# A change to a kernel

A Trainium2 kernel in raw Bass. Each change is traced through the code before it is run; then its result is given, and at the end why.

## The inputs

The reference program's inputs, by name, type and shape:

~~~text
x: float32 [4, 256, 256]
fside_BxSxS_0: float32 [4, 256, 256]
cond_512: float32 [4, 64]
L0_cond_w: float32 [256]
L0_cond_u: float32 [256]
L0_ffn_router: float32 [256, 8]
L0_ffn_w_up_gate: float32 [8, 256, 352]
L0_ffn_w_down: float32 [8, 176, 256]
L0_ffn_shared_w_up_gate: float32 [256, 1408]
L0_ffn_shared_w_down: float32 [704, 256]
L1_cond_w: float32 [256]
L1_cond_u: float32 [256]
L1_ffn_W_up: float32 [256, 256]
L1_ffn_W_down: float32 [256, 256]
L1_ffn_W_gate: float32 [8, 256]
L1_ffn_W_expert: float32 [256, 256]
~~~

## The kernel

This version passes the check below. Parts that the changes do not touch are left out, as marked.

~~~python
from contextlib import ExitStack
import concourse.bass as bass
from concourse import mybir
F32 = mybir.dt.float32
BF16 = mybir.dt.bfloat16
U32 = mybir.dt.uint32
ALU = mybir.AluOpType
ACT = mybir.ActivationFunctionType
AX = mybir.AxisListType
P = 128
B, T, C = 4, 256, 256
CH = C // P
NT = B * T // P
TB = T // P
E, CAP = 8, 320
I, J = 176, 704
IA = 112
IB = I - IA
JC = J // P
JR = J - JC * P
SLOTS = E * CAP
SLOT_TILES = (CAP + P - 1) // P
EXP30 = 10686474581524.463
ROUNDS = ((0, 2), (2, 3), (3, 4))
NCHUNK = JC + 1
L1W = CH * (3 * C + E)
SPLIT = 1
TURN_AT = (6, 9, 14)
ROUTE_AT = (6, 9, 14)
RANK_AT = (8, 11, 15)
PLACE_AT = (7, 10, 14)
FETCH_AT = 23
STEPS = 6
STEPS0 = (6, 0, 0, 3, 1, 0, 1, 1, 0, 2, 2, 1, 1, 0, 0, 0, 0, 0, 0)
STEPS1 = (0, 0, 0, 0, 0, 0, 0, 0, 0, 0, 0, 0, 0, 0, 1, 0, 0, 2, 0, 1, 1, 1, 0, 3, 0, 2, 1, 4, 1, 0, 0, 1, 0, 2, 0)
DOWN_BEHIND = (8, 13, 18)
TAKE_BEHIND = (10, 16, 17)
GATE_AT = (0, 5)
SPREAD = {0: 1, 1: 4, 10: 5, 11: 5, 14: 5, 15: 8}
H0_ON_VECTOR = (0, 3)
def adaln_ffn(nc, x_cm, x_tm, k_cm, cond, wu, router, sup, sdn, mup, mdn, l1w, out):
    slots_in = nc.dram_tensor("slots_in", (SLOTS, C), F32).ap()
    slots_out = nc.dram_tensor("slots_out", (SLOTS, C), F32).ap()
    with ExitStack() as ctx:
        def sb(name, shape, dt=F32):
            return ctx.enter_context(nc.sbuf_tensor(name, shape, dt))
        def sem(name):
            return ctx.enter_context(nc.semaphore(name))
        def sems(name, n):
            return [sem(f"{name}{i}") for i in range(n)]
        k = sb("k", [P, B, CH, T])
# ... lines 52 to 69 left out
        rise = sb("rise", [P, 2, B, CH])
        gain = sb("gain", [P, 2, B, CH])
        turn = sb("turn", [P, CH, P + E])
        sup_s = sb("sup_s", [P, CH * 2 * J])
        sdn_s = sb("sdn_s", [P, NCHUNK, C])
        mup_s = sb("mup_s", [P, E, CH, 2 * I])
        mdn_s = sb("mdn_s", [IA, E, 2, C])
        ident = sb("ident", [P, P])
        before = sb("before", [P, P], BF16)
        ones = sb("ones", [P, P], BF16)
        iota_e = sb("iota_e", [P, E])
        gate_a = sb("gate_a", [P, 2, CAP])
        hid = sb("hid", [P, 2, NCHUNK, T])
        buf = sb("buf", [P, 2, 5, C])
        bufT = sb("bufT", [P, 2, CH, 2 * CAP])
        hidm = sb("hidm", [IA, 2, 2, SLOT_TILES * P])
        outb = sb("outb", [P, 2, 3, C])
        zero = outb[:].rearrange("p k r d -> p (k r d)")[:, 0:512]
        got = ek[:].rearrange("p b c t -> p (b c t)").rearrange("p (k n d) -> p k n d", k=2, n=TB * 2)
        got2 = ekv[:].rearrange("p b c t -> p (b c t)").rearrange("p (k n d) -> p k n d", k=2, n=TB * 2)
        h1, hid1 = (hid[:, i, 0:2 * CH].rearrange("p (k c) t -> p k c t", k=2) for i in range(2))
        l1_s = htok[:].rearrange("p n d -> p (n d)")[:, 0:L1W]
        lg = sb("lg", [P, NT, E])
        top8 = sb("top8", [P, NT, 8])
# ... lines 94 to 111 left out
        rw = sb("rw", [P, B, 3, TB])
        def bank(name):
            return ctx.enter_context(nc.psum_tensor(name, [P, 512], F32))
        hb = [bank(f"hb{i}") for i in range(3)] + [bank("dk")]
        dn = [bank(f"dn{i}") for i in range(2)]
        tp = [bank(f"tp{i}") for i in range(2)]
        decay = hb[3][:, 0:2 * B * CH].rearrange("p (l b c) -> p l b c", l=2, b=B)
        shared = [("shared", b, j) for b in range(B) for j in range(NCHUNK)]
        chunks = shared[:(B - 1) * NCHUNK + SPLIT]
        nearly = len(chunks)
        chunks += [("expert", e, j) for e in range(E) for j in range(2)]
        nlate = len(chunks)
        chunks += shared[nearly:]
        nchunks = len(chunks)
        chunk_banks, unit = [], 0
        for kind, _, j in chunks:
            n = 2 if kind == "expert" and j == 0 else 1
            chunk_banks.append([(unit + i) % 3 for i in range(n)])
            unit += n
# ... lines 131 to 139 left out
        def chunk_before(c):
            need = 0
            for b_ in chunk_banks[c]:
                last = max((i for i in range(c) if b_ in chunk_banks[i]), default=-1)
                need = max(need, last + 1)
            return need
# ... lines 146 to 148 left out
        ld_mup, ld_mdn = sems("ld_mup", E // 2), sem("ld_mdn")
# ... lines 150 to 152 left out
        padded = sem("padded")
# ... lines 154 to 182 left out
        silu_ready = sem("silu_ready")
        hid_ready = sem("hid_ready")
        sh_ready = sem("sh_ready")
        sh_taken = sem("sh_taken")
        scattered = sem("scattered")
        ld_head = sems("ld_head", E // 2)
        ld_buf = sems("ld_buf", E // 2)
        btp_ready = sem("btp_ready")
        bufT_ready = sem("bufT_ready")
        mo_ready = sem("mo_ready")
        mo_taken = sem("mo_taken")
        written = sems("written", 2)
        q1_ready = sem("q1_ready")
        gathered = sems("gathered", B)
        x1_ready = sem("x1_ready")
        x1T_ready = sem("x1T_ready")
        tanh1_done = sem("tanh1_done")
        h1_gated = sem("h1_gated")
# ... lines 201 to 206 left out
        ex_taken = sem("ex_taken")
        ex_added = sem("ex_added")
        y_ready = sem("y_ready")
        y_done = sem("y_done")
        stored = sem("stored")
        block = ctx.enter_context(nc.Block())
        def got_of(b, j, i):
            g = got if b < 2 else got2
            return g[:, j, (b % 2) * TB + i]
        def store_expert(sp, e):
            sp.wait_ge(mo_taken, 2 * (e + 1))
            rows = slots_out[e * CAP:(e + 1) * CAP]
            sp.dma_start(rows[0:2 * P].rearrange("(r p) d -> p r d", p=P), outb[:, e % 2, 0:2]).then_inc(written[e % 2], 16)
            sp.dma_start(rows[2 * P:CAP], outb[0:CAP - 2 * P, e % 2, 2]).then_inc(written[e % 2], 16)
        @block.sync
        def _(sp):
            sp.dma_start(wu_s[:], wu).then_inc(ld_small, 16)
            sp.dma_start(cond_s[:], cond.unsqueeze(0).to_broadcast([P, B, 64])).then_inc(ld_cond, 16)
            sp.dma_start(k[:, 0], k_cm[:, 0]).then_inc(ld_k[0], 16)
            sp.dma_start(xc[:, 0], x_cm[:, 0]).then_inc(ld_x[0], 16)
            sp.dma_start(turn[:, 0, P:], router[:, 0]).then_inc(ld_router, 16)
            sp.dma_start(turn[:, 1, 0:E], router[:, 1]).then_inc(ld_router, 16)
            for b in range(1, B):
                sp.dma_start(k[:, b], k_cm[:, b]).then_inc(ld_k[b], 16)
            sp.dma_start(xc[:, 1], x_cm[:, 1]).then_inc(ld_x[1], 16)
            for i, (a, z) in enumerate(((0, 1024), (1024, 2048), (2048, 2 * CH * J))):
                sp.dma_start(sup_s[:, a:z], sup[:, a:z]).then_inc(ld_sup[i], 16)
            sp.dma_start(xc[:, 2], x_cm[:, 2]).then_inc(ld_x[2], 16)
            sp.dma_start(sdn_s[:, 0:JC], sdn[0:JC * P].rearrange("(j p) d -> p j d", p=P)).then_inc(ld_sdn, 16)
            sp.dma_start(sdn_s[0:JR, JC], sdn[JC * P:J]).then_inc(ld_sdn, 16)
            sp.dma_start(xc[:, 3], x_cm[:, 3]).then_inc(ld_x[3], 16)
            sp.dma_start(xt[:], x_tm).then_inc(ld_xt, 16)
            sp.wait_ge(consts, 1)
            for i in range(10):
                sp.dma_start(slots_in[i * 256:(i + 1) * 256].rearrange("(p r) d -> p (r d)", r=2),
                             zero).then_inc(zeroed, 16)
            def load_mup(q):
                sp.dma_start(mup_s[:, 2 * q:2 * q + 2], mup[:, 2 * q:2 * q + 2]).then_inc(ld_mup[q], 16)
            load_mup(0)
            sp.dma_start(mdn_s[:, :, 0], mdn[:, 0:IA].rearrange("e i d -> i e d")).then_inc(ld_mdn, 16)
            sp.dma_start(mdn_s[0:IB, :, 1], mdn[:, IA:I].rearrange("e i d -> i e d")).then_inc(ld_mdn, 16)
            for q in range(1, E // 2):
                load_mup(q)
            def load_pair(q):
                if q >= 2:
                    sp.wait_ge(btp_ready, 3 * (q - 1))
                rows = slots_in[q * 2 * CAP:(q + 1) * 2 * CAP].rearrange("(r p) d -> p r d", p=P)
                sp.dma_start(buf[:, q % 2, 0:2], rows[:, 0:2]).then_inc(ld_head[q], 16)
                sp.dma_start(buf[:, q % 2, 2:], rows[:, 2:]).then_inc(ld_buf[q], 16)
            sp.wait_ge(scattered, 16 * 2 * NT)
            load_pair(0)
            load_pair(1)
            sp.dma_start(l1_s, l1w).then_inc(ld_l1, 16)
            for q in range(E // 2):
                if q + 2 < E // 2:
                    load_pair(q + 2)
                store_expert(sp, 2 * q)
                store_expert(sp, 2 * q + 1)
            for n in range(NT):
                sp.wait_ge(y_done, n + 1)
                sp.dma_start(out[n * P:(n + 1) * P], xt[:, n]).then_inc(stored, 16)
            sp.wait_ge(stored, 16 * NT)
        @block.gpsimd
        def _(pool):
            nc.gpsimd.memset(zero, 0.0).then_inc(consts, 1)
            nc.gpsimd.memset(ident[:], 0.0).then_inc(consts, 1)
            nc.gpsimd.memset(ones[:], 1.0).then_inc(consts, 1)
            for e in range(E):
                nc.gpsimd.memset(iota_e[:, e:e + 1], float(e)).then_inc(consts, 1)
            pool.wait_ge(consts, 3 + E)
            nc.gpsimd.affine_select(out=ident[:], in_=ident[:], compare_op=ALU.not_equal, fill=1.0, base=0,
                                    pattern=[[-1, P]], channel_multiplier=1).then_inc(consts, 1)
# ... lines 279 to 284 left out
            def values(b):
                pool.wait_ge(ek_capped, b + 1)
                nc.gpsimd.tensor_tensor(ekv[:, b], ek[:, b], k[:, b], ALU.mult).then_inc(ekv_ready, 1)
            def bonus(l, b):
                n = l * B + b
                pool.wait_ge(capped, n + 1)
                if 2 <= n < B + 2:
                    pool.wait_ge(q0_ready[n - 2], 1)
                elif n >= B + 2:
                    pool.wait_ge(q1_ready, n - 1 - B)
                nc.gpsimd.tensor_tensor(euv[:, n % 2], euk[:, l, b], k[:, b], ALU.mult).then_inc(euv_ready, 1)
            def numerator(l, b):
                n = l * B + b
                pool.wait_ge(euv_ready, n + 1)
                pool.wait_ge(bwd_done, 4 * (n + 1))
                nc.gpsimd.tensor_tensor(euv[:, n % 2], euv[:, n % 2], nf[:], ALU.add).then_inc(num_ready[n], 1)
            def gate_h0(b):
                pool.wait_ge(num_ready[b], 1)
                pool.wait_ge(den_ready, CH * (b + 1))
                nc.gpsimd.tensor_tensor(euv[:, b % 2], euv[:, b % 2], euk[:, 0, b], ALU.mult).then_inc(q0_ready[b], 1)
                pool.wait_ge(q0_ready[b], 1)
                pool.wait_ge(gate_ready, b + 1)
                nc.gpsimd.tensor_tensor(xc[:, b], xc[:, b], euv[:, b % 2], ALU.mult).then_inc(h0_ready[b], 1)
            def scatter(n):
                for j in range(2):
                    nc.gpsimd.indirect_dma_start(
                        out=slots_in, out_offset=bass.IndirectOffsetOnAxis(ap=put_at[:, j, n:n + 1], axis=0),
                        in_=htok[:, n], in_offset=None, bounds_check=SLOTS - 1, oob_is_err=False).then_inc(scattered, 16)
            spread = [0]
            def scatter_behind(step):
                while spread[0] < SPREAD.get(step, 0):
                    for r, (b0, b1) in enumerate(ROUNDS):
                        if spread[0] == b0 * TB:
                            if r == 0:
                                pool.wait_ge(zeroed, 160)
                            pool.wait_ge(put_ready, r + 1)
                            pool.wait_ge(htok_ready, b1 * TB)
                    scatter(spread[0])
                    spread[0] += 1
            values(0)
            bonus(0, 0)
            values(1)
            pads = (hid[JR:P, :, JC], sdn_s[JR:P, JC], hidm[IB:IA, :, 1], mdn_s[IB:IA, :, 1], hidm[0:IB, :, 1, CAP:], hidm[:, :, 0, CAP:])
            pool.wait_ge(ekv_ready, 2)
            for i, pad in enumerate(pads):
                nc.gpsimd.memset(pad, 0.0).then_inc(padded, 1)
                pool.wait_ge(padded, i + 1)
            for b in range(B):
                if b not in H0_ON_VECTOR:
# ... lines 334 to 341 left out
                    values(b + 2)
                    scatter_behind(4 * b + 3)
            scatter_behind(4 * B - 1)
            for b in range(B):
                bonus(1, b)
                numerator(1, b)
            pool.wait_ge(written[0], 32 * (E // 2))
            pool.wait_ge(written[1], 32 * (E // 2))
            pool.wait_ge(q1_ready, B)
            pool.wait_ge(routed, 1)
            for b in range(B):
                for i in range(TB):
                    for j in range(2):
                        nc.gpsimd.indirect_dma_start(
                            out=got_of(b, j, i), out_offset=None, in_=slots_out,
                            in_offset=bass.IndirectOffsetOnAxis(ap=get_at[:, j, b * TB + i:b * TB + i + 1], axis=0)).then_inc(gathered[b], 16)
            for b in range(1, B - 1):
                for i in range(TB):
                    n = b * TB + i
                    pool.wait_ge(ex_taken, n + 1)
                    nc.gpsimd.tensor_tensor(xt[:, n], nf[:, i], xt[:, n], ALU.add).then_inc(ex_added, 1)
        @block.scalar
        def _(act):
            act.wait_ge(ld_small, 16)
            nc.scalar.activation(ew[:, 0], wu_s[:, 0:2], ACT.Exp).then_inc(exp_done, 1)
            act.wait_ge(exp_done, 1)
            nc.scalar.activation(ew[:, 1], ew[:, 0], ACT.Exp, scale=-1.0).then_inc(exp_done, 1)
            act.wait_ge(vec, 1)
            nc.scalar.activation(gate_t[:, 0], zsum[:], ACT.Exp, scale=-1.0).then_inc(exp_done, 1)
            def exp_k(b):
                act.wait_ge(ld_k[b], 16)
                nc.scalar.activation(ek[:, b], k[:, b], ACT.Exp).then_inc(ek_done, 1)
            def exp_uk(l, b):
                for c in range(CH):
                    nc.scalar.activation(euk[:, l, b, c], k[:, b, c], ACT.Exp, bias=wu_s[:, 2 + l, c:c + 1]).then_inc(euk_done, 1)
            def gate_x(b):
                act.wait_ge(ld_x[b], 16)
                nc.scalar.activation(xc[:, b], xc[:, b], ACT.Tanh, scale=0.5).then_inc(tanh_done, 1)
                act.wait_ge(tanh_done, b + 1)
                if b == 0:
                    act.wait_ge(oscale_ready, 1)
                nc.scalar.activation(xc[:, b], xc[:, b], ACT.Identity, bias=oscale[:, b:b + 1], scale=oscale[:, b:b + 1]).then_inc(gate_ready, 1)
            def scale_fwd(l, b, part):
                fwd, dst = ((df, gd), (nf, gn))[part]
                for c in range(CH):
                    n = 4 * (l * B + b) + CH * part + c + 1
                    act.wait_ge(fwd_done, n)
                    if n > 4:
                        act.wait_ge(bwd_done, n - 4)
                    nc.scalar.activation(dst[:, c, 0:T - 1], fwd[:, c, 0:T - 1], ACT.Copy,
                                         scale=gain[:, l, b, c:c + 1]).then_inc(scaled, 1)
            def scales(c):
                for l, b, step in plan[c]:
                    if step < 2:
                        scale_fwd(l, b, step)
            exp_k(0)
            exp_uk(0, 0)
            act.wait_ge(gain_ready, 1)
            scale_fwd(0, 0, 0)
            exp_k(1)
# ... lines 402 to 411 left out
            def turned(b):
                act.wait_ge(htp_ready, b + 1)
                for i in range(TB):
                    rows = tp[i][:, 0:2 * (P + E)].rearrange("p (c d) -> p c d", d=P + E)[:, :, 0:P]
                    nc.scalar.copy(htok[:, b * TB + i].rearrange("p (c d) -> p c d", d=P), rows).then_inc(htok_ready, 1)
                for i in range(TB):
                    nc.scalar.copy(lg[:, b * TB + i], tp[i][:, P:P + E]).then_inc(lg_ready, 1)
            def silu(c):
                act.wait_ge(up_ready, c + 1)
                if c >= 2:
                    act.wait_ge(hid_ready, c - 1)
                bank0 = hb[chunk_banks[c][0]]
                kind, _, j = chunks[c]
                if kind == "shared":
                    if j < JC:
                        src, dst = bank0[:, 0:T], gate_a[:, c % 2, 0:T]
                    else:
                        src, dst = bank0[P - JR:P, 0:T], gate_a[0:JR, c % 2, 0:T]
                elif j == 0:
                    src, dst = bank0[0:IA, 0:CAP], gate_a[0:IA, c % 2]
                else:
                    src, dst = bank0[P - IB:P, 0:CAP], gate_a[0:IB, c % 2]
                nc.scalar.activation(dst, src, ACT.Silu).then_inc(silu_ready, 1)
            def take_bufT(t):
                q, i = divmod(t, 3)
                act.wait_ge(btp_ready, t + 1)
                n = min(2, 5 - 2 * i)
                dst = bufT[:, q % 2, :, 2 * i * P:(2 * i + n) * P]
                src = tp[t % 2][:, 0:n * CH * P].rearrange("p (c s) -> p c s", c=CH)
                nc.scalar.copy(dst, src).then_inc(bufT_ready, 1)
            def take_out(e):
                if e >= 2:
                    act.wait_ge(written[e % 2], 32 * (e // 2))
                act.wait_ge(mo_ready, 2 * e + 1)
                nc.scalar.copy(outb[:, e % 2, 0:2], dn[0][:].rearrange("p (r d) -> p r d", r=2)).then_inc(mo_taken, 1)
                act.wait_ge(mo_ready, 2 * e + 2)
                nc.scalar.copy(outb[0:CAP - 2 * P, e % 2, 2], dn[1][0:CAP - 2 * P, 0:C]).then_inc(mo_taken, 1)
            turned(0)
            for c in range(nearly):
                if c in TURN_AT:
                    turned(1 + TURN_AT.index(c))
                scales(c)
                silu(c)
                if c in GATE_AT:
                    gate_x(2 + GATE_AT.index(c))
                for r, (b0, b1) in enumerate(ROUNDS):
                    if c == ROUTE_AT[r]:
                        act.wait_ge(dtop_ready, r + 1)
                        nc.scalar.activation(dth[:, b0 * TB:b1 * TB], dtop[:, b0 * TB:b1 * TB], ACT.Tanh, scale=0.5).then_inc(dth_ready, 1)
            for t in range(3):
                take_bufT(t)
            for e in range(E + 1):
                turned_pair = e % 2 == 0 and e + 2 < E
                t = 3 * (e // 2 + 1)
                if e < E:
                    scales(nearly + 2 * e)
                    silu(nearly + 2 * e)
                    scales(nearly + 2 * e + 1)
                    silu(nearly + 2 * e + 1)
                if turned_pair:
                    take_bufT(t)
                    take_bufT(t + 1)
                if e % 2 == 1 and e + 1 < E:
                    take_bufT(3 * (e + 1) // 2 + 2)
                if e >= 1:
                    take_out(e - 1)
            scales(nlate)
            for c in range(nlate, nchunks):
                silu(c)
            def tanh_x1(b):
                act.wait_ge(x1T_ready, b + 1)
                if b >= 2:
                    act.wait_ge(ex_ready, b - 1)
                nc.scalar.activation(h1[:, b % 2], tp[b % 2][:].rearrange("p (c t) -> p c t", c=CH), ACT.Tanh, scale=0.5).then_inc(tanh1_done, 1)
            tanh_x1(0)
            for b in range(B):
                act.wait_ge(up1_ready, b + 1)
                if b >= 2:
                    act.wait_ge(y_ready, TB * (b - 1))
                nc.scalar.activation(hid1[:, b % 2], hb[b % 2][:].rearrange("p (c t) -> p c t", c=CH), ACT.Relu).then_inc(hid1_ready, 1)
                if b + 1 < B:
                    tanh_x1(b + 1)
                act.wait_ge(dtop1_ready, b + 1)
                nc.scalar.activation(dth1[:, b], dtop1[:, b], ACT.Tanh, scale=0.5).then_inc(dth1_ready, 1)
                if 1 <= b < B - 1:
                    act.wait_ge(rw_ready, b + 1)
                    for i in range(TB):
                        if b >= 2:
                            act.wait_ge(ex_added, (b - 2) * TB + i + 1)
                        nc.scalar.activation(nf[:, i], hb[2 + i][:, 0:C], ACT.Copy, scale=rw[:, b, 2, i:i + 1]).then_inc(ex_taken, 1)
        @block.vector
        def _(v):
            ticks = [0]
            def tick(ins):
                ticks[0] += 1
                ins.then_inc(vec, 1)
                return ticks[0]
            def after(n):
                v.wait_ge(vec, n)
# ... lines 511 to 521 left out
            nc.vector.tensor_scalar(oscale[:], gate_t[:, 2], 0.1, 0.4, ALU.mult, ALU.add).then_inc(oscale_ready, 1)
            def forward(src, fwd, l, b):
                for c in range(CH):
                    d = decay[:, l, b, c:c + 1].to_broadcast([P, T])
                    nc.vector.tensor_tensor_scan(fwd[:, c], d, src[:, b, c], 0.0, ALU.mult, ALU.add).then_inc(fwd_done, 1)
            def backward(both, gained, l, b, first):
                for c in range(CH):
                    v.wait_ge(scaled, first + c)
                    d = decay[:, l, b, c:c + 1].to_broadcast([P, T - 1])
                    nc.vector.tensor_tensor_scan(rev(both[:, c, 0:T - 1]), d, rev(gained[:, c, 0:T - 1]), both[:, c, T - 1:T],
                                                 ALU.mult, ALU.add).then_inc(bwd_done, 1)
            def cap_ek(b):
                v.wait_ge(ek_done, b + 1)
                nc.vector.tensor_scalar(ek[:, b], ek[:, b], EXP30, None, ALU.min).then_inc(ek_capped, 1)
            def cap_euk(l, b):
                v.wait_ge(euk_done, CH * (l * B + b + 1))
                nc.vector.tensor_scalar(euk[:, l, b], euk[:, l, b], EXP30, None, ALU.min).then_inc(capped, 1)
# ... lines 539 to 585 left out
            def hidden(c):
                v.wait_ge(silu_ready, c + 1)
                banks = [hb[i] for i in chunk_banks[c]]
                kind, b, j = chunks[c]
                if kind == "shared":
                    if b >= 2:
                        v.wait_ge(sh_ready, b - 1)
                    if j < JC:
                        up, g, dst = banks[0][:, T:2 * T], gate_a[:, c % 2, 0:T], hid[:, b % 2, j]
                    else:
                        up, g, dst = banks[0][0:JR, 0:T], gate_a[0:JR, c % 2, 0:T], hid[0:JR, b % 2, j]
                else:
                    e = b
                    if e >= 2:
                        v.wait_ge(mo_ready, 2 * (e - 1))
                    if j == 0:
                        up, g, dst = banks[1][0:IA, 0:CAP], gate_a[0:IA, c % 2], hidm[:, e % 2, 0, 0:CAP]
                    else:
                        up, g, dst = banks[0][0:IB, 0:CAP], gate_a[0:IB, c % 2], hidm[0:IB, e % 2, 1, 0:CAP]
                nc.vector.tensor_tensor(dst, up, g, ALU.mult).then_inc(hid_ready, 1)
            def take_shared(b):
                v.wait_ge(sh_ready, b + 1)
                if b == 0:
                    v.wait_ge(ld_xt, 16)
                t = xt[:, b * TB:(b + 1) * TB]
                nc.vector.tensor_tensor(t, dn[b % 2][:].rearrange("p (n d) -> p n d", n=TB), t, ALU.add).then_inc(sh_taken, 1)
            def route(r):
                b0, b1 = ROUNDS[r]
# ... lines 614 to 644 left out
            def fetch():
                tick(nc.vector.tensor_scalar(posc[:], pos[:], float(CAP - 1), None, ALU.min))
                after(tick(nc.vector.tensor_scalar(valid[:], pos[:], float(CAP), None, ALU.is_lt)))
                tick(nc.vector.scalar_tensor_tensor(out=get_at[:], in0=eidx[:], scalar=float(CAP), in1=posc[:],
                                                    op0=ALU.mult, op1=ALU.add))
                v.wait_ge(dth_ready, len(ROUNDS))
                tick(nc.vector.tensor_scalar(cw[:, 0], dth[:], 0.5, 0.5, ALU.mult, ALU.add))
                after(tick(nc.vector.tensor_scalar(cw[:, 1], dth[:], -0.5, 0.5, ALU.mult, ALU.add)))
                nc.vector.tensor_tensor(cw[:], cw[:], valid[:], ALU.mult).then_inc(routed, 1)
# ... lines 654 to 693 left out
            def gate_x1(b):
                v.wait_ge(tanh1_done, b + 1)
                for c in range(CH):
                    nc.vector.scalar_tensor_tensor(out=h1[:, b % 2, c], in0=h1[:, b % 2, c], scalar=1.0, in1=euk[:, 1, b, c],
                                                   op0=ALU.add, op1=ALU.mult).then_inc(h1_gated, 1)
# ... lines 699 to 702 left out
            for b in range(B):
# ... lines 704 to 726 left out
                for i in range(TB):
# ... lines 728 to 732 left out
                    v.wait_ge(y_ready, n_ + 1)
                    nc.vector.tensor_tensor(xt[:, n_], dn[i][:, 0:C], xt[:, n_], ALU.add).then_inc(y_done, 1)
        @block.tensor
        def _(pe):
            def mm(dst, w, m, first, last):
                return nc.tensor.matmul(dst, w, m, start=first, stop=last)
            def turn_rows(b):
# ... lines 740 to 750 left out
                last.then_inc(htp_ready, 1)
            def shared_up(u):
                _, b, j = chunks[u]
                if b == 0 and j % 2 == 0:
                    pe.wait_ge(ld_sup[j // 2], 16)
                if chunk_before(u):
                    pe.wait_ge(hid_ready, chunk_before(u))
                bank_ = hb[chunk_banks[u][0]]
                for half in range(2 if j < JC else 1):
                    for c in range(CH):
                        wcols = 2 * P if j < JC else 2 * JR
                        at = j * CH * 2 * P + c * wcols + half * P
                        last = mm(bank_[:, half * T:half * T + T], sup_s[:, at:at + P], xc[:, b, c], c == 0, c == CH - 1)
                last.then_inc(up_ready, 1)
            def shared_down(b, tiles=range(TB)):
                if b == 0:
                    pe.wait_ge(ld_sdn, 32)
                    pe.wait_ge(padded, 6)
                last_chunk = chunks.index(("shared", b, JC))
                pe.wait_ge(hid_ready, last_chunk)
                if b >= 2:
                    pe.wait_ge(sh_taken, b - 1)
                if b == B - 1:
                    pe.wait_ge(mo_taken, 2 * E)
                for i in tiles:
                    for j in range(NCHUNK):
                        if j == JC and i == 0:
                            pe.wait_ge(hid_ready, last_chunk + 1)
                        last = mm(dn[b % 2][:, i * C:(i + 1) * C], hid[:, b % 2, j, i * P:(i + 1) * P], sdn_s[:, j],
                                  j == 0, j == NCHUNK - 1)
                if i == TB - 1:
                    last.then_inc(sh_ready, 1)
            def ranks(r):
                b0, b1 = ROUNDS[r]
                n0, n1 = b0 * TB, b1 * TB
                pe.wait_ge(hot_ready, r + 1)
                pe.wait_ge(lg_ready, b1 * TB)
                mm(tp[0][:, n0 * E:n1 * E], before[:], hot[:, n0:n1], True, n1 == 1)
                for n in range(n1 - 1):
                    lo = max(n + 1, n0)
                    last = mm(tp[0][:, lo * E:n1 * E], ones[:], hot[:, n:n + 1].to_broadcast([P, n1 - lo, E]), False, n == n1 - 2)
                last.then_inc(pos_ready, 1)
# ... lines 793 to 795 left out
            for u in range(nearly):
# ... lines 797 to 802 left out
                if u in DOWN_BEHIND:
                    shared_down(DOWN_BEHIND.index(u))
            def slots_T(t):
                q, i = divmod(t, 3)
                if i < 2:
                    pe.wait_ge((ld_head, ld_buf)[i][q], 16)
                if t >= 2:
                    pe.wait_ge(bufT_ready, t - 1)
                else:
                    pe.wait_ge(put_ready, len(ROUNDS))
                n = min(2, 5 - 2 * i)
                for c in range(CH):
                    for k_ in range(n):
                        at = (c * n + k_) * P
                        last = nc.tensor.transpose(tp[t % 2][:, at:at + P], buf[:, q % 2, 2 * i + k_, c * P:(c + 1) * P], ident[:])
                last.then_inc(btp_ready, 1)
            def expert_up(e):
                pe.wait_ge(ld_mup[e // 2], 16)
                pe.wait_ge(bufT_ready, 3 * (e // 2) + 2 + e % 2)
                for j in range(2):
                    u = nearly + 2 * e + j
                    pe.wait_ge(hid_ready, chunk_before(u))
                    for half in range(2 - j):
                        at, m = (half * IA, IA) if j == 0 else (2 * IA, 2 * IB)
                        for c in range(CH):
                            last = mm(hb[chunk_banks[u][half]][0:m, 0:CAP], mup_s[:, e, c, at:at + m],
                                      bufT[:, (e // 2) % 2, c, (e % 2) * CAP:(e % 2 + 1) * CAP], c == 0, c == CH - 1)
                    last.then_inc(up_ready, 1)
            def expert_down(e):
                if e == 0:
                    pe.wait_ge(sh_taken, B - 1)
                    pe.wait_ge(ld_mdn, 32)
                pe.wait_ge(hid_ready, nearly + 2 * e + 2)
                for r in range(SLOT_TILES):
                    if e >= 1 and r != 1:
                        pe.wait_ge(mo_taken, 2 * (e - 1) + (1 if r == 0 else 2))
                    for j in range(2):
                        last = mm(dn[r // 2][:, (r % 2) * C:(r % 2 + 1) * C], hidm[:, e % 2, j, r * P:(r + 1) * P],
                                  mdn_s[:, e, j], j == 0, j == 1)
                    if r >= 1:
                        last.then_inc(mo_ready, 1)
            for t in range(3):
                slots_T(t)
            for e in range(E + 1):
                turned_pair = e % 2 == 0 and e + 2 < E
                t = 3 * (e // 2 + 1)
                if e < E:
                    expert_up(e)
                if turned_pair:
                    slots_T(t)
                    slots_T(t + 1)
                if e % 2 == 1 and e + 1 < E:
                    slots_T(3 * (e + 1) // 2 + 2)
                if e >= 1:
                    expert_down(e - 1)
            for u in range(nlate, nchunks):
                shared_up(u)
            shared_down(B - 1, range(TB - 1))
            def turn_x1(b):
                if b >= 2:
                    pe.wait_ge(tanh1_done, b - 1)
                for i in range(TB):
                    pe.wait_ge(x1_ready, b * TB + i + 1)
                    for c in range(CH):
                        last = nc.tensor.transpose(tp[b % 2][:, c * T + i * P:c * T + (i + 1) * P], xt[:, b * TB + i, c * P:(c + 1) * P], ident[:])
                last.then_inc(x1T_ready, 1)
            pe.wait_ge(bufT_ready, 3 * (E // 2))
            turn_x1(0)
            shared_down(B - 1, range(TB - 1, TB))
# ... lines 872 to 901 left out
def rev(a):
    return a[:, ::-1]
def _lay_out(x, fside_BxSxS_0, cond_512, L0_cond_w, L0_cond_u, L0_ffn_router, L0_ffn_w_up_gate, L0_ffn_w_down,
# ... lines 905 to 907 left out
    def channels(a):
        return a.transpose(2, 0, 1).reshape(CH, P, B, T).transpose(1, 2, 0, 3)
    def rows(w):
        return w.reshape(CH, P, -1).transpose(1, 0, 2)
    g, u = L0_ffn_shared_w_up_gate[:, :J], L0_ffn_shared_w_up_gate[:, J:]
    sup = [rows(np.concatenate([g[:, j * P:(j + 1) * P], u[:, j * P:(j + 1) * P]], 1)).reshape(P, -1) for j in range(JC)]
    sup.append(rows(np.concatenate([u[:, JC * P:], g[:, JC * P:]], 1)).reshape(P, -1))
    m = L0_ffn_w_up_gate
    mg, mu = m[:, :, :I], m[:, :, I:]
    mup = np.concatenate([mg[..., :IA], mu[..., :IA], mu[..., IA:], mg[..., IA:]], 2)
    return {
        "x_cm": channels(x),
        "x_tm": x.reshape(NT, P, C).transpose(1, 0, 2),
        "k_cm": channels(fside_BxSxS_0),
        "cond": cond_512,
        "wu": np.stack([L0_cond_w, L1_cond_w, L0_cond_u, L1_cond_u]).reshape(4, CH, P).transpose(2, 0, 1),
        "router": rows(L0_ffn_router),
        "sup": np.concatenate(sup, 1),
        "sdn": L0_ffn_shared_w_down,
        "mup": mup.reshape(E, CH, P, 2 * I).transpose(2, 0, 1, 3),
# ... lines 928 to 931 left out
def kernel(**inputs):
    import numpy as np
    import concourse.bacc as bacc
    from concourse.bass_utils import run_bass_kernel_spmd
    arrays = {n: np.ascontiguousarray(a) for n, a in _lay_out(**{n: np.asarray(a) for n, a in inputs.items()}).items()}
    nc = bacc.Bacc("TRN2", target_bir_lowering=False, num_devices=1)
    args = {n: nc.dram_tensor(n, a.shape, F32, kind="ExternalInput").ap() for n, a in arrays.items()}
    out = nc.dram_tensor("out", (B * T, C), F32, kind="ExternalOutput").ap()
    adaln_ffn(nc, **args, out=out)
    r = run_bass_kernel_spmd(nc, [arrays], core_ids=[0])
    return r.results[0]["out"].reshape(B, T, C)
~~~

## The check

Each version is built for the chip and then run in the instruction-level simulator with its race detector on. The run must end, and the outputs must be finite and agree with the reference within bounds. A version can fail by a data race, a semaphore race, a deadlock, NaN or inf, wrong values, a read of memory that it has not written, or a refusal by the build. The simulator fills memory that was never written with NaN and refuses most reads of bytes that still belong to an earlier tile. The race detector takes semaphore waits and drains, with what follows from them, as order. Queue order serves between TensorE's matmuls and transposes, except in the row-tile case below; on another engine it does not order a compute instruction's write after an earlier compute instruction's read, whatever the distance. It also counts as data races, when nothing orders them, two engines on one PSUM bank and 32-partition quadrant, reads included; two matmuls from different row tiles of one tiling mode into one bank and quadrant; and two Pool instructions in which different Q7 cores both read or both write the same 16 partitions, the cores being counted from each operand's start partition. A wait on an engine's compute instruction covers its earlier compute instructions. Most reads of SBUF or PSUM bytes last written under another tensor's name are refused, padding included.

## Change 1, to the kernel above

~~~diff
--- before.py
+++ after.py
@@ -20,6 +20,7 @@
 JR = J - JC * P
 SLOTS = E * CAP
 SLOT_TILES = (CAP + P - 1) // P
+OUT_ORDER = (2, 0, 1)
 EXP30 = 10686474581524.463
 ROUNDS = ((0, 2), (2, 3), (3, 4))
 NCHUNK = JC + 1
@@ -73,7 +74,8 @@
         sup_s = sb("sup_s", [P, CH * 2 * J])
         sdn_s = sb("sdn_s", [P, NCHUNK, C])
         mup_s = sb("mup_s", [P, E, CH, 2 * I])
-        mdn_s = sb("mdn_s", [IA, E, 2, C])
+        mdn_s = sb("mdn_s", [IA, E, C])
+        mdn_t = sb("mdn_t", [P, E // 2, C])
         ident = sb("ident", [P, P])
         before = sb("before", [P, P], BF16)
         ones = sb("ones", [P, P], BF16)
@@ -82,9 +84,10 @@
         hid = sb("hid", [P, 2, NCHUNK, T])
         buf = sb("buf", [P, 2, 5, C])
         bufT = sb("bufT", [P, 2, CH, 2 * CAP])
-        hidm = sb("hidm", [IA, 2, 2, SLOT_TILES * P])
-        outb = sb("outb", [P, 2, 3, C])
-        zero = outb[:].rearrange("p k r d -> p (k r d)")[:, 0:512]
+        hidm = sb("hidm", [IA, 4, SLOT_TILES * P])
+        hidt = sb("hidt", [P, 2, SLOT_TILES * P])
+        outb = sb("outb", [P, 2 * SLOT_TILES, C])
+        zero = outb[:].rearrange("p r d -> p (r d)")[:, 0:512]
         got = ek[:].rearrange("p b c t -> p (b c t)").rearrange("p (k n d) -> p k n d", k=2, n=TB * 2)
         got2 = ekv[:].rearrange("p b c t -> p (b c t)").rearrange("p (k n d) -> p k n d", k=2, n=TB * 2)
         h1, hid1 = (hid[:, i, 0:2 * CH].rearrange("p (k c) t -> p k c t", k=2) for i in range(2))
@@ -115,6 +118,7 @@
         hb = [bank(f"hb{i}") for i in range(3)] + [bank("dk")]
         dn = [bank(f"dn{i}") for i in range(2)]
         tp = [bank(f"tp{i}") for i in range(2)]
+        eb = dn + tp[1:]
         decay = hb[3][:, 0:2 * B * CH].rearrange("p (l b c) -> p l b c", l=2, b=B)
         shared = [("shared", b, j) for b in range(B) for j in range(NCHUNK)]
         chunks = shared[:(B - 1) * NCHUNK + SPLIT]
@@ -189,9 +193,10 @@
         ld_buf = sems("ld_buf", E // 2)
         btp_ready = sem("btp_ready")
         bufT_ready = sem("bufT_ready")
-        mo_ready = sem("mo_ready")
+        mo_ready = sems("mo_ready", 3)
+        half_ready = sem("half_ready")
         mo_taken = sem("mo_taken")
-        written = sems("written", 2)
+        written = sem("written")
         q1_ready = sem("q1_ready")
         gathered = sems("gathered", B)
         x1_ready = sem("x1_ready")
@@ -210,14 +215,21 @@
         y_done = sem("y_done")
         stored = sem("stored")
         block = ctx.enter_context(nc.Block())
+        def turned_in(t):
+            return tp[t % 2 if t < 6 else 0]
+        def turned_behind(e):
+            q = e // 2
+            behind = (3 * q + 2, 3 * q + 3) if e % 2 == 0 else (3 * q + 4,)
+            return [t for t in behind if t < 3 * (E // 2)]
         def got_of(b, j, i):
             g = got if b < 2 else got2
             return g[:, j, (b % 2) * TB + i]
         def store_expert(sp, e):
-            sp.wait_ge(mo_taken, 2 * (e + 1))
+            at, rest = ((0, 2), (4, 3))[e % 2]
+            sp.wait_ge(mo_taken, SLOT_TILES * (e // 2 + 1))
             rows = slots_out[e * CAP:(e + 1) * CAP]
-            sp.dma_start(rows[0:2 * P].rearrange("(r p) d -> p r d", p=P), outb[:, e % 2, 0:2]).then_inc(written[e % 2], 16)
-            sp.dma_start(rows[2 * P:CAP], outb[0:CAP - 2 * P, e % 2, 2]).then_inc(written[e % 2], 16)
+            sp.dma_start(rows[0:2 * P].rearrange("(r p) d -> p r d", p=P), outb[:, at:at + 2]).then_inc(written, 16)
+            sp.dma_start(rows[2 * P:CAP], outb[0:CAP - 2 * P, rest]).then_inc(written, 16)
         @block.sync
         def _(sp):
             sp.dma_start(wu_s[:], wu).then_inc(ld_small, 16)
@@ -243,8 +255,10 @@
             def load_mup(q):
                 sp.dma_start(mup_s[:, 2 * q:2 * q + 2], mup[:, 2 * q:2 * q + 2]).then_inc(ld_mup[q], 16)
             load_mup(0)
-            sp.dma_start(mdn_s[:, :, 0], mdn[:, 0:IA].rearrange("e i d -> i e d")).then_inc(ld_mdn, 16)
-            sp.dma_start(mdn_s[0:IB, :, 1], mdn[:, IA:I].rearrange("e i d -> i e d")).then_inc(ld_mdn, 16)
+            sp.dma_start(mdn_s[:], mdn[:, 0:IA].rearrange("e i d -> i e d")).then_inc(ld_mdn, 16)
+            ends = mdn[:, IA:I].rearrange("(q k) i d -> k i q d", k=2)
+            for i in range(2):
+                sp.dma_start(mdn_t[i * IB:(i + 1) * IB], ends[i]).then_inc(ld_mdn, 16)
             for q in range(1, E // 2):
                 load_mup(q)
             def load_pair(q):
@@ -324,7 +338,7 @@
             values(0)
             bonus(0, 0)
             values(1)
-            pads = (hid[JR:P, :, JC], sdn_s[JR:P, JC], hidm[IB:IA, :, 1], mdn_s[IB:IA, :, 1], hidm[0:IB, :, 1, CAP:], hidm[:, :, 0, CAP:])
+            pads = (hid[JR:P, :, JC], sdn_s[JR:P, JC], hidm[:, :, CAP:], hidt[:, :, CAP:])
             pool.wait_ge(ekv_ready, 2)
             for i, pad in enumerate(pads):
                 nc.gpsimd.memset(pad, 0.0).then_inc(padded, 1)
@@ -345,8 +359,7 @@
             for b in range(B):
                 bonus(1, b)
                 numerator(1, b)
-            pool.wait_ge(written[0], 32 * (E // 2))
-            pool.wait_ge(written[1], 32 * (E // 2))
+            pool.wait_ge(written, 32 * E)
             pool.wait_ge(q1_ready, B)
             pool.wait_ge(routed, 1)
             for b in range(B):
@@ -421,7 +434,7 @@
                 if c >= 2:
                     act.wait_ge(hid_ready, c - 1)
                 bank0 = hb[chunk_banks[c][0]]
-                kind, _, j = chunks[c]
+                kind, b, j = chunks[c]
                 if kind == "shared":
                     if j < JC:
                         src, dst = bank0[:, 0:T], gate_a[:, c % 2, 0:T]
@@ -429,23 +442,24 @@
                         src, dst = bank0[P - JR:P, 0:T], gate_a[0:JR, c % 2, 0:T]
                 elif j == 0:
                     src, dst = bank0[0:IA, 0:CAP], gate_a[0:IA, c % 2]
+                elif b % 2 == 0:
+                    src, dst = bank0[P - IB:P, 0:CAP], gate_a[0:IB, c % 2]
                 else:
-                    src, dst = bank0[P - IB:P, 0:CAP], gate_a[0:IB, c % 2]
+                    src, dst = bank0[0:IB, 0:CAP], gate_a[P - IB:P, c % 2]
                 nc.scalar.activation(dst, src, ACT.Silu).then_inc(silu_ready, 1)
             def take_bufT(t):
                 q, i = divmod(t, 3)
                 act.wait_ge(btp_ready, t + 1)
                 n = min(2, 5 - 2 * i)
                 dst = bufT[:, q % 2, :, 2 * i * P:(2 * i + n) * P]
-                src = tp[t % 2][:, 0:n * CH * P].rearrange("p (c s) -> p c s", c=CH)
+                src = turned_in(t)[:, 0:n * CH * P].rearrange("p (c s) -> p c s", c=CH)
                 nc.scalar.copy(dst, src).then_inc(bufT_ready, 1)
-            def take_out(e):
-                if e >= 2:
-                    act.wait_ge(written[e % 2], 32 * (e // 2))
-                act.wait_ge(mo_ready, 2 * e + 1)
-                nc.scalar.copy(outb[:, e % 2, 0:2], dn[0][:].rearrange("p (r d) -> p r d", r=2)).then_inc(mo_taken, 1)
-                act.wait_ge(mo_ready, 2 * e + 2)
-                nc.scalar.copy(outb[0:CAP - 2 * P, e % 2, 2], dn[1][0:CAP - 2 * P, 0:C]).then_inc(mo_taken, 1)
+            def take_out(q):
+                if q >= 1:
+                    act.wait_ge(written, 64 * q)
+                for i in OUT_ORDER:
+                    act.wait_ge(mo_ready[i], q + 1)
+                    nc.scalar.copy(outb[:, 2 * i:2 * i + 2], eb[i][:].rearrange("p (r d) -> p r d", r=2)).then_inc(mo_taken, 1)
             turned(0)
             for c in range(nearly):
                 if c in TURN_AT:
@@ -458,25 +472,20 @@
                     if c == ROUTE_AT[r]:
                         act.wait_ge(dtop_ready, r + 1)
                         nc.scalar.activation(dth[:, b0 * TB:b1 * TB], dtop[:, b0 * TB:b1 * TB], ACT.Tanh, scale=0.5).then_inc(dth_ready, 1)
-            for t in range(3):
-                take_bufT(t)
-            for e in range(E + 1):
-                turned_pair = e % 2 == 0 and e + 2 < E
-                t = 3 * (e // 2 + 1)
-                if e < E:
-                    scales(nearly + 2 * e)
-                    silu(nearly + 2 * e)
-                    scales(nearly + 2 * e + 1)
-                    silu(nearly + 2 * e + 1)
-                if turned_pair:
+            take_bufT(0)
+            take_bufT(1)
+            for e in range(E):
+                for c in range(nearly + 2 * e, nearly + 2 * e + 2):
+                    scales(c)
+                    silu(c)
+                for t in turned_behind(e):
                     take_bufT(t)
-                    take_bufT(t + 1)
-                if e % 2 == 1 and e + 1 < E:
-                    take_bufT(3 * (e + 1) // 2 + 2)
-                if e >= 1:
-                    take_out(e - 1)
+                if e % 2 == 1 and e >= 3:
+                    take_out(e // 2 - 1)
             scales(nlate)
-            for c in range(nlate, nchunks):
+            silu(nlate)
+            take_out(E // 2 - 1)
+            for c in range(nlate + 1, nchunks):
                 silu(c)
             def tanh_x1(b):
                 act.wait_ge(x1T_ready, b + 1)
@@ -596,12 +605,14 @@
                         up, g, dst = banks[0][0:JR, 0:T], gate_a[0:JR, c % 2, 0:T], hid[0:JR, b % 2, j]
                 else:
                     e = b
-                    if e >= 2:
-                        v.wait_ge(mo_ready, 2 * (e - 1))
+                    if e >= 4:
+                        v.wait_ge(mo_ready[0], e // 2 - 1)
+                        v.wait_ge(mo_ready[1], e // 2 - 1)
+                    at = e % 2 * IB
                     if j == 0:
-                        up, g, dst = banks[1][0:IA, 0:CAP], gate_a[0:IA, c % 2], hidm[:, e % 2, 0, 0:CAP]
+                        up, g, dst = banks[1][0:IA, 0:CAP], gate_a[0:IA, c % 2], hidm[:, e % 4, 0:CAP]
                     else:
-                        up, g, dst = banks[0][0:IB, 0:CAP], gate_a[0:IB, c % 2], hidm[0:IB, e % 2, 1, 0:CAP]
+                        up, g, dst = banks[0][at:at + IB, 0:CAP], gate_a[at:at + IB, c % 2], hidt[at:at + IB, e // 2 % 2, 0:CAP]
                 nc.vector.tensor_tensor(dst, up, g, ALU.mult).then_inc(hid_ready, 1)
             def take_shared(b):
                 v.wait_ge(sh_ready, b + 1)
@@ -765,13 +776,13 @@
             def shared_down(b, tiles=range(TB)):
                 if b == 0:
                     pe.wait_ge(ld_sdn, 32)
-                    pe.wait_ge(padded, 6)
+                    pe.wait_ge(padded, 4)
                 last_chunk = chunks.index(("shared", b, JC))
                 pe.wait_ge(hid_ready, last_chunk)
                 if b >= 2:
                     pe.wait_ge(sh_taken, b - 1)
                 if b == B - 1:
-                    pe.wait_ge(mo_taken, 2 * E)
+                    pe.wait_ge(mo_taken, SLOT_TILES * (E // 2))
                 for i in tiles:
                     for j in range(NCHUNK):
                         if j == JC and i == 0:
@@ -807,14 +818,14 @@
                 if i < 2:
                     pe.wait_ge((ld_head, ld_buf)[i][q], 16)
                 if t >= 2:
-                    pe.wait_ge(bufT_ready, t - 1)
+                    pe.wait_ge(bufT_ready, t - 1 if t <= 6 else t)
                 else:
                     pe.wait_ge(put_ready, len(ROUNDS))
                 n = min(2, 5 - 2 * i)
                 for c in range(CH):
                     for k_ in range(n):
                         at = (c * n + k_) * P
-                        last = nc.tensor.transpose(tp[t % 2][:, at:at + P], buf[:, q % 2, 2 * i + k_, c * P:(c + 1) * P], ident[:])
+                        last = nc.tensor.transpose(turned_in(t)[:, at:at + P], buf[:, q % 2, 2 * i + k_, c * P:(c + 1) * P], ident[:])
                 last.then_inc(btp_ready, 1)
             def expert_up(e):
                 pe.wait_ge(ld_mup[e // 2], 16)
@@ -828,34 +839,54 @@
                             last = mm(hb[chunk_banks[u][half]][0:m, 0:CAP], mup_s[:, e, c, at:at + m],
                                       bufT[:, (e // 2) % 2, c, (e % 2) * CAP:(e % 2 + 1) * CAP], c == 0, c == CH - 1)
                     last.then_inc(up_ready, 1)
-            def expert_down(e):
+            def down_tile(e, r):
+                bank_, half = (((0, 0), (0, 1), (1, 0)), ((2, 0), (2, 1), (1, 1)))[e % 2][r]
+                return bank_, half, eb[bank_][:, half * C:(half + 1) * C]
+            def down_main(e):
+                q = e // 2
                 if e == 0:
                     pe.wait_ge(sh_taken, B - 1)
-                    pe.wait_ge(ld_mdn, 32)
-                pe.wait_ge(hid_ready, nearly + 2 * e + 2)
+                    pe.wait_ge(ld_mdn, 48)
+                if e == 1:
+                    pe.wait_ge(bufT_ready, 6)
+                pe.wait_ge(hid_ready, nearly + 2 * e + 1)
                 for r in range(SLOT_TILES):
-                    if e >= 1 and r != 1:
-                        pe.wait_ge(mo_taken, 2 * (e - 1) + (1 if r == 0 else 2))
-                    for j in range(2):
-                        last = mm(dn[r // 2][:, (r % 2) * C:(r % 2 + 1) * C], hidm[:, e % 2, j, r * P:(r + 1) * P],
-                                  mdn_s[:, e, j], j == 0, j == 1)
-                    if r >= 1:
-                        last.then_inc(mo_ready, 1)
-            for t in range(3):
-                slots_T(t)
-            for e in range(E + 1):
-                turned_pair = e % 2 == 0 and e + 2 < E
-                t = 3 * (e // 2 + 1)
-                if e < E:
-                    expert_up(e)
-                if turned_pair:
+                    bank_, half, dst = down_tile(e, r)
+                    if q >= 1:
+                        pe.wait_ge(mo_taken, SLOT_TILES * (q - 1) + OUT_ORDER.index(bank_) + 1)
+                    nc.tensor.matmul(dst, hidm[:, e % 4, r * P:(r + 1) * P], mdn_s[:, e],
+                                     start=half == 0, stop=False, skip_group_check=True)
+            def down_end(e, r):
+                rows = slice(e % 2 * IB, (e % 2 + 1) * IB)
+                return nc.tensor.matmul(down_tile(e, r)[2], hidt[rows, e // 2 % 2, r * P:(r + 1) * P], mdn_t[rows, e // 2],
+                                        start=False, stop=True, skip_group_check=True)
+            def down_ends(q):
+                pe.wait_ge(hid_ready, nearly + 4 * q + 4)
+                down_end(2 * q, 2).then_inc(half_ready, 1)
+                down_end(2 * q + 1, 0)
+                down_end(2 * q, 0)
+                down_end(2 * q + 1, 1).then_inc(mo_ready[2], 1)
+                down_end(2 * q, 1).then_inc(mo_ready[0], 1)
+                pe.wait_ge(half_ready, q + 1)
+                down_end(2 * q + 1, 2).then_inc(mo_ready[1], 1)
+            slots_T(0)
+            slots_T(1)
+            for e in range(E):
+                expert_up(e)
+                turns = turned_behind(e)
+                for t in turns[:1]:
                     slots_T(t)
-                    slots_T(t + 1)
-                if e % 2 == 1 and e + 1 < E:
-                    slots_T(3 * (e + 1) // 2 + 2)
-                if e >= 1:
-                    expert_down(e - 1)
-            for u in range(nlate, nchunks):
+                if e >= 2:
+                    down_main(e - 2)
+                for t in turns[1:]:
+                    slots_T(t)
+                if e >= 2 and e % 2 == 1:
+                    down_ends(e // 2 - 1)
+            shared_up(nlate)
+            down_main(E - 2)
+            down_main(E - 1)
+            down_ends(E // 2 - 1)
+            for u in range(nlate + 1, nchunks):
                 shared_up(u)
             shared_down(B - 1, range(TB - 1))
             def turn_x1(b):
@@ -914,7 +945,9 @@
     sup.append(rows(np.concatenate([u[:, JC * P:], g[:, JC * P:]], 1)).reshape(P, -1))
     m = L0_ffn_w_up_gate
     mg, mu = m[:, :, :I], m[:, :, I:]
-    mup = np.concatenate([mg[..., :IA], mu[..., :IA], mu[..., IA:], mg[..., IA:]], 2)
+    mains = np.concatenate([mg[..., :IA], mu[..., :IA]], 2)
+    ends = np.stack([np.concatenate((mu[e, :, IA:], mg[e, :, IA:])[::1 if e % 2 == 0 else -1], 1) for e in range(E)])
+    mup = np.concatenate([mains, ends], 2)
     return {
         "x_cm": channels(x),
         "x_tm": x.reshape(NT, P, C).transpose(1, 0, 2),
~~~

### Trace

1. Hunks in order.
 - `OUT_ORDER = (2, 0, 1)` is added.
 - `mdn_s` becomes [112, 8, 256]; new `mdn_t` [128, 4, 256].
 - `hidm` becomes [112, 4, 384]; new `hidt` [128, 2, 384]; `outb` becomes [128, 6, 256]; `zero` is its first 512 columns.
 - `eb = dn + tp[1:]` is dn0, dn1, tp1.
 - `mo_ready` becomes three semaphores, `half_ready` is new, `written` becomes one.
 - `turned_in`, `turned_behind` and `store_expert` change the transpose banks and the store indices.
 - SP loads `mdn_s` and two halves of `mdn_t`. Pool has four pads and one `written` wait.
 - ACT: `silu`, `take_bufT`, `take_out` and the expert loop.
 - Vector: `hidden`. PE: `padded`, `mo_taken`, `slots_T`, `down_main`, `down_end`, `down_ends` and the loops. Host: `mup`.

2. Constants: IB = 64, CAP = 320, SLOT_TILES = 3, NCHUNK = 6, nearly = 19, nlate = 35. Space per partition: `mdn_s` goes from 16384 to 8192 bytes, `mdn_t` adds 4096, `hidm` stays 6144, `hidt` adds 3072. The net is 1024 bytes less. PSUM has the same eight banks.

3. Weights. `"(q k) i d -> k i q d"` with k=2 makes `ends[i]` [64, 4, 256] for experts 2q+i, put in rows 64i to 64i+63. `down_end` reads `mdn_t[rows, e // 2]` with rows from `e % 2`, so expert 5 reads rows 64-127 at index 2, which is its own data. Three DMAs give 48, and the wait is `ld_mdn, 48`. Each buffer is written under its own name.

4. Host order against `silu`. Even experts have [mu, mg]: bank rows 0-63 are up, 64-127 gate. Silu moves `bank0[P - IB:P]` to `gate_a[0:IB]`; `hidden` uses at = 0. Odd experts have [mg, mu]: silu takes rows 0-63 into `gate_a[64:128]`, and `hidden` uses rows 64-127 of bank, gate and `hidt`. Starts are 0 or 64 with 64 partitions, and `hidden` has one PSUM input. The width is 224 + 128 = 352 = 2I.

5. Pads. `hidm[:, :, CAP:]` and `hidt[:, :, CAP:]` cover columns 320-383 of every slot. The r=2 tile reads 256-383, all written by `hidden` or the pads. There are 4 increments, and `pe.wait_ge(padded, 4)` precedes every expert down matmul. All 128 output partitions of each half are written, so the full-bank ACT copy reads no unwritten bytes.

6. Does `start` lose a partial sum? The Trainium skill on PSUM says the first matmul clears the bits of the whole bank on the quadrants written, and one without it overwrites where the bit is clear. Main of the even expert: dn0 half 0 start, dn0 half 1 no start, dn1 half 0 start. Odd: tp1 half 0 start, tp1 half 1 none, dn1 half 1 none. Half 0 always comes first in its bank, and no later start hits that bank before the ends. The ends use `start=False` and add. `skip_group_check=True` states the interleaving. The sums are right.

7. Row tiles. Mains have K = 112 from partition 0, so they occupy the full-height mode. Ends have K = 64 at partition 0 (even) or 64 (odd): two row tiles of one mode. `down_ends` issues dn1/even, tp1/odd, dn0/even, tp1/odd, dn0/even, then waits `half_ready, q + 1`, then dn1/odd. Only dn1 gets both tiles. Can they meet? `half_ready` is on the first one, and the wait orders the last after it. In the next pair dn1 is written after `mo_taken`, which follows `mo_ready[1]`. Between a main and an end the modes differ and the 112-row main occupies the row groups both ends use. The check's conflict rule names one tiling mode, so queue order is left to serve here. This is the least directly documented order.

8. Transposes. `turned_behind` gives e=0: 2,3; 1: 4; 2: 5,6; 3: 7; 4: 8,9; 5: 10; 6: 11; 7: none. PE and ACT both begin with 0,1, so each t is made and taken once, in order. Banks: t=2..5 alternate and need bufT_ready t-1; t=6 in tp0 follows t=4 and needs 5; t=7 follows t=6 in tp0 and needs 7. The wait expression gives exactly these. The last tp1 transpose is t=5, and main(1) waits `bufT_ready, 6`.

9. `bufT` reuse. t=6 is issued at e=2 after expert_up(0) and (1), and ACT writes only after btp_ready 7. t=9 comes at e=4 after expert_up(2) and (3). Reads: expert_up(2) needs 5 and t=4 is taken at e=1; expert_up(4) needs 8 and t=7 is taken at e=3; expert_up(7) needs 12 and t=11 is taken at e=6. `buf` reload for pair 3 waits btp_ready 6, reached at e=2.

10. Hidden slots. Expert 4 writes `hidm` slot 0 and `hidt` slot 0 after `mo_ready[0]` and `mo_ready[1]` reach 1. The latter is on the last end of pair 0, so every reader of pair 0 has finished. Expert 6 waits for 2. Reads: main(e) waits 19+2e+1, the count after chunk (e, 0); ends(q) wait 19+4q+4, the count after chunk (2q+1, 1).

11. Output banks. `take_out` increments in the order tp1, dn0, dn1. Main(2) waits mo_taken 2 for dn0 and 3 for dn1; main(3) waits 1 for tp1 and 3 for dn1. Last, main(6) waits 8 and 9, main(7) waits 7 and 9. Each exceeds the copy of its bank. shared_down(3) waits 12, before turn_x1 reuses tp1. No PE and ACT access to one bank meets there.

12. Stores. Even experts store outb 0,1 and 2; odd store 4,5 and 3. The copies put dn0 in 0,1, dn1 in 2,3 (even, odd), tp1 in 4,5. `written` gains 64 per pair; take_out(q) waits 64q, and pair q stores need mo_taken 3(q+1), so no later increment can fill the wait. Pool waits 256, the total. First writes to `outb` against the `zero` DMA reads: zeroed 160, then scattered, ld_head, btp_ready and bufT_ready lead to them.

13. Deadlock? At e=3 PE does up(3), T7, main(1), ends(0). ACT does silus, take 7, take_out(0). SP then stores experts 0 and 1; load_pair(3) follows, feeding T9 at e=4. Main(2) at e=4 waits only for take_out(0). hidden(4) waits for ends(0), issued before up(4); hidden(6) waits for ends(1), issued at e=5 before up(6). Tail: PE does shared_up(35), main(6), main(7), ends(3); ACT does silu(35), take_out(3). take_out(2) at ACT e=7 precedes and needs ends(2) from PE e=7. ends(3) needs hid_ready 35, which the expert chunks give. No cycle appears.

14. Left-out lines (the vector plan, wkv, combine) could hold another use of `mo_taken`; the printed lines show none with an old count.

15. Weighing: no fault was found. The riskiest new access is the odd expert's end into dn1 from row tile 64, closed by `pe.wait_ge(half_ready, q + 1)`. The remaining doubt is the treatment of full-height mains against 64-row ends. The forecast is a pass.

Verdict before the run: it passes the check (chance of passing: 82 in 100).

### Result

The version passed the check. It also gave the right result on a Trainium2 chip.

## Why change 1 passed

A near version failed with a data race:

~~~text
PsumBankConflict: PSUM bank conflict (core 0): PE WRITE(dn1) and the earlier PE WRITE(dn1) both use PSUM bank 5, partitions 0-31, and nothing orders them: the earlier instruction is PE instruction #200 and engine PE is only synchronized with PE instructions through #185. PSUM collision: two Tensor Engine matmuls from different row tiles (stationary operands at SBUF partitions 64 and 0, tiling mode 64x128) write the same PSUM bank quadrant (partitions 0-127 and 0-127) without ordering. The PE array runs different row tiles of one tiling mode concurrently; on trn2 this is NRT error 1004 (PSUM_COLLISION) at 4 or more fp32 columns per matmul and silently wrong sums at 1-2 columns.
[cut]
~~~

From that version to this one (the hunks that bear on the fault; 4 others are left out):

~~~diff
--- before.py
+++ after.py
@@ -193,5 +194,6 @@
         btp_ready = sem("btp_ready")
         bufT_ready = sem("bufT_ready")
-        mo_ready = sem("mo_ready")
+        mo_ready = sems("mo_ready", 3)
+        half_ready = sem("half_ready")
         mo_taken = sem("mo_taken")
         written = sem("written")
@@ -837,6 +840,7 @@
                                       bufT[:, (e // 2) % 2, c, (e % 2) * CAP:(e % 2 + 1) * CAP], c == 0, c == CH - 1)
                     last.then_inc(up_ready, 1)
-            def down_tile(t):
-                return eb[t // 2][:, t % 2 * C:(t % 2 + 1) * C]
+            def down_tile(e, r):
+                bank_, half = (((0, 0), (0, 1), (1, 0)), ((2, 0), (2, 1), (1, 1)))[e % 2][r]
+                return bank_, half, eb[bank_][:, half * C:(half + 1) * C]
             def down_main(e):
                 q = e // 2
@@ -848,19 +852,22 @@
                 pe.wait_ge(hid_ready, nearly + 2 * e + 1)
                 for r in range(SLOT_TILES):
-                    t = e % 2 * SLOT_TILES + r
+                    bank_, half, dst = down_tile(e, r)
                     if q >= 1:
-                        pe.wait_ge(mo_taken, SLOT_TILES * (q - 1) + t // 2 + 1)
-                    nc.tensor.matmul(down_tile(t), hidm[:, e % 4, r * P:(r + 1) * P], mdn_s[:, e],
-                                     start=t % 2 == 0, stop=False, skip_group_check=True)
+                        pe.wait_ge(mo_taken, SLOT_TILES * (q - 1) + OUT_ORDER.index(bank_) + 1)
+                    nc.tensor.matmul(dst, hidm[:, e % 4, r * P:(r + 1) * P], mdn_s[:, e],
+                                     start=half == 0, stop=False, skip_group_check=True)
+            def down_end(e, r):
+                rows = slice(e % 2 * IB, (e % 2 + 1) * IB)
+                return nc.tensor.matmul(down_tile(e, r)[2], hidt[rows, e // 2 % 2, r * P:(r + 1) * P], mdn_t[rows, e // 2],
+                                        start=False, stop=True, skip_group_check=True)
             def down_ends(q):
                 pe.wait_ge(hid_ready, nearly + 4 * q + 4)
-                for r in range(SLOT_TILES):
-                    for i in range(2):
-                        rows = slice(i * IB, (i + 1) * IB)
-                        last = nc.tensor.matmul(down_tile(i * SLOT_TILES + r), hidt[rows, q % 2, r * P:(r + 1) * P], mdn_t[rows, q],
-                                                start=False, stop=True, skip_group_check=True)
-                        if r + i >= 2 or (r, i) == (1, 0):
-                            if (r, i) != (1, 1):
-                                last.then_inc(mo_ready, 1)
+                down_end(2 * q, 2).then_inc(half_ready, 1)
+                down_end(2 * q + 1, 0)
+                down_end(2 * q, 0)
+                down_end(2 * q + 1, 1).then_inc(mo_ready[2], 1)
+                down_end(2 * q, 1).then_inc(mo_ready[0], 1)
+                pe.wait_ge(half_ready, q + 1)
+                down_end(2 * q + 1, 2).then_inc(mo_ready[1], 1)
             slots_T(0)
             slots_T(1)
~~~

The likeliest break is the shared bank dn1. `down_tile` puts the even expert's third tile in half 0 of dn1 and the odd expert's in half 1. Their `down_end` matmuls read `hidt` from partitions 0 and 64, two row tiles of one tiling mode. The check's rule, repeated by the message and in the Trainium skill on PSUM, calls two such writes to one bank and quadrant a collision unless something orders them.

Here the even end goes first with `.then_inc(half_ready, 1)`. Four ends to dn0 and tp1 follow, then `pe.wait_ge(half_ready, q + 1)` precedes the odd end. No other bank takes ends from both row tiles.

The near version numbered tiles by `t = e % 2 * SLOT_TILES + r`, so t=3 (partition 64) and t=2 (partition 0) both fell in `eb[1]`, which is dn1. Its loop issued t=3 before t=2 with no wait between. The message names dn1, partitions 64 and 0, mode 64x128: that pair, likely of the first expert pair.

Splitting `mo_ready` also gives each bank its own completion count under the new order, matched by `OUT_ORDER`. The chip run gave the right result too.

The trace in hindsight. The forecast was right, and step 7 decided it by naming the dn1 pair and its wait. Step 11 is false in "Each exceeds the copy of its bank": the waits equal that copy's count, as 8 for dn0, 9 for dn1 and 7 for tp1 in the last pair. Step 13 is false in "Main(2) at e=4 waits only for take_out(0)": it also waits `hid_ready` at 19 + 4 + 1 = 24. Neither changes the outcome. The result settles for the checker step 7's doubt about 112-row mains beside 64-row ends. Step 14 rested on left-out lines, and the pass shows no fault there.

To carry over. When a contraction is split so that matmuls of one tiling mode read stationary operands from partitions 0 and 64, list the PSUM bank each writes, and where both row tiles meet in one bank and quadrant look for a semaphore wait or a drain between them, since queue order does not serve there.
